# Moving the last sequence's step-size tail from the projection phase into the first scan row, with a reordered scalar-engine projection loop

A Trainium2 kernel in raw Bass, reviewed for correctness before it was run.

## The reference

~~~python
import numpy as np
import jax
import jax.numpy as jnp
def _softmax(x, axis=-1):
    return jax.nn.softmax(x, axis=axis)
def _gelu(x):
    return jax.nn.gelu(x, approximate=True)
def _silu(x):
    return jax.nn.silu(x)
def _sigmoid(x):
    return jax.nn.sigmoid(x)
def _layernorm(x, axis=-1, eps=1e-05):
    m = jnp.mean(x, axis=axis, keepdims=True)
    v = jnp.var(x, axis=axis, keepdims=True)
    return (x - m) / jnp.sqrt(v + eps)
def _scatter_add(tgt, idx, src, axis=0):
    return tgt.at[idx].add(src)
def _segment_sum(src, seg, n):
    return jax.ops.segment_sum(src, seg, n)
kernel_name = 'mk_hybrid_d1_jaxref_r8_45168e'
def setup_inputs(seed: int=0):
    np.random.seed(seed)
    _w = jnp.asarray
    def _L0_attn_a_setup():
        import jax, jax.numpy as jnp
        import numpy as np
        D_MODEL = 128
        D_STATE = 16
        DT_RANK = 64
        DT_MIN = 0.001
        DT_MAX = 0.1
        key = jax.random.key(seed)
        ks = jax.random.split(key, 7)
        B, S = (2, 256)
        return {'x': jax.random.normal(ks[0], (B, S, D_MODEL), jnp.float32), 'w_in': jax.random.normal(ks[1], (D_MODEL, D_MODEL), jnp.float32) / np.sqrt(D_MODEL).astype(np.float32), 'w_x': jax.random.normal(ks[2], (D_MODEL, DT_RANK + 2 * D_STATE), jnp.float32) / np.sqrt(D_MODEL).astype(np.float32), 'w_dt': jax.random.normal(ks[3], (DT_RANK, D_MODEL), jnp.float32) / np.sqrt(DT_RANK).astype(np.float32), 'b_dt': jnp.zeros((D_MODEL,), jnp.float32), 'A_log': jax.random.normal(ks[5], (D_MODEL, D_STATE), jnp.float32) * 0.5, 'Dp': jax.random.normal(ks[6], (D_MODEL,), jnp.float32)}
    _L0_attn_a_in = _L0_attn_a_setup()
    def _L0_attn_b_setup():
        import jax, jax.numpy as jnp
        import numpy as np
        D = 128
        FW = 64
        DEPTH = 2
        E = D * (DEPTH + 1)
        B, L = (2, 512)
        def _fftconv(x_bdl, h, bias_d):
            Lq = x_bdl.shape[-1]
            n = 2 * Lq
            Xf = jnp.fft.rfft(x_bdl, n=n)
            Hf = jnp.fft.rfft(h, n=n) / n
            y = jnp.fft.irfft(Xf * Hf, n=n, norm='forward')[..., :Lq]
            return y + x_bdl * bias_d[:, None]
        key = jax.random.key(seed)
        ks = jax.random.split(key, 12)
        s = lambda k, shape, scale: jax.random.normal(k, shape, dtype=jnp.float32) * scale
        return {'x': jax.random.normal(ks[0], (B, L, D), dtype=jnp.float32), 'w_in': s(ks[1], (D, E), 0.02), 'b_in': jnp.zeros((E,), jnp.float32), 'w_conv': s(ks[2], (E, 1, 3), 0.5), 'b_conv': jnp.zeros((E,), jnp.float32), 'w1': s(ks[3], (3, FW), 0.5), 'b1': jnp.zeros((FW,), jnp.float32), 'w2': s(ks[4], (FW, FW), 0.1), 'b2': jnp.zeros((FW,), jnp.float32), 'w3': s(ks[5], (FW, D), 0.1), 'filt_bias': jax.random.normal(ks[6], (D,), dtype=jnp.float32), 'w_out': s(ks[7], (D, D), 0.02), 'b_out': jnp.zeros((D,), jnp.float32)}
    _L0_attn_b_in = _L0_attn_b_setup()
    def _L0_ffn_setup():
        import jax, jax.numpy as jnp
        import numpy as np
        key = jax.random.key(seed)
        ks = jax.random.split(key, 5)
        B, T, D, E = (4, 256, 128, 8)
        inputs = jax.random.normal(ks[0], (B, T, D), dtype=jnp.float32)
        Wr = jax.random.normal(ks[1], (D, E), dtype=jnp.float32) * 0.02
        br = jnp.zeros((E,), dtype=jnp.float32)
        W1 = jax.random.normal(ks[2], (E, D, D), dtype=jnp.float32) * 0.02
        b1 = jnp.zeros((E, D), dtype=jnp.float32)
        W2 = jax.random.normal(ks[3], (E, D, D), dtype=jnp.float32) * 0.02
        b2 = jnp.zeros((E, D), dtype=jnp.float32)
        return {'inputs': inputs, 'Wr': Wr, 'br': br, 'W1': W1, 'b1': b1, 'W2': W2, 'b2': b2}
    _L0_ffn_in = _L0_ffn_setup()
    _d = {'L0_attn_a_x': _L0_attn_a_in['x'], 'L0_attn_a_w_in': _L0_attn_a_in['w_in'], 'L0_attn_a_w_x': _L0_attn_a_in['w_x'], 'L0_attn_a_w_dt': _L0_attn_a_in['w_dt'], 'L0_attn_a_b_dt': _L0_attn_a_in['b_dt'], 'L0_attn_a_A_log': _L0_attn_a_in['A_log'], 'L0_attn_a_Dp': _L0_attn_a_in['Dp'], 'L0_attn_b_w_in': _L0_attn_b_in['w_in'], 'L0_attn_b_b_in': _L0_attn_b_in['b_in'], 'L0_attn_b_w_conv': _L0_attn_b_in['w_conv'], 'L0_attn_b_b_conv': _L0_attn_b_in['b_conv'], 'L0_attn_b_w1': _L0_attn_b_in['w1'], 'L0_attn_b_b1': _L0_attn_b_in['b1'], 'L0_attn_b_w2': _L0_attn_b_in['w2'], 'L0_attn_b_b2': _L0_attn_b_in['b2'], 'L0_attn_b_w3': _L0_attn_b_in['w3'], 'L0_attn_b_filt_bias': _L0_attn_b_in['filt_bias'], 'L0_attn_b_w_out': _L0_attn_b_in['w_out'], 'L0_attn_b_b_out': _L0_attn_b_in['b_out'], 'L0_ffn_Wr': _L0_ffn_in['Wr'], 'L0_ffn_br': _L0_ffn_in['br'], 'L0_ffn_W1': _L0_ffn_in['W1'], 'L0_ffn_b1': _L0_ffn_in['b1'], 'L0_ffn_W2': _L0_ffn_in['W2'], 'L0_ffn_b2': _L0_ffn_in['b2']}
    _x0 = _d['L0_attn_a_x']
    _d['L0_attn_a_x'] = jax.random.normal(jax.random.fold_in(jax.random.key(seed), 1), (4, 1024, 128), dtype=_x0.dtype)
    del _x0
    return _d
def reference(L0_attn_a_x, L0_attn_a_w_in, L0_attn_a_w_x, L0_attn_a_w_dt, L0_attn_a_b_dt, L0_attn_a_A_log, L0_attn_a_Dp, L0_attn_b_w_in, L0_attn_b_b_in, L0_attn_b_w_conv, L0_attn_b_b_conv, L0_attn_b_w1, L0_attn_b_b1, L0_attn_b_w2, L0_attn_b_b2, L0_attn_b_w3, L0_attn_b_filt_bias, L0_attn_b_w_out, L0_attn_b_b_out, L0_ffn_Wr, L0_ffn_br, L0_ffn_W1, L0_ffn_b1, L0_ffn_W2, L0_ffn_b2):
    def _L0_attn_a_ref(x, w_in, w_x, w_dt, b_dt, A_log, Dp):
        import jax, jax.numpy as jnp
        import numpy as np
        D_MODEL = 128
        D_STATE = 16
        DT_RANK = 64
        DT_MIN = 0.001
        DT_MAX = 0.1
        x_in = jnp.einsum('bsd,de->bse', x, w_in)
        proj = jnp.einsum('bsd,dp->bsp', x_in, w_x)
        dt_low, Bm, Cm = jnp.split(proj, [DT_RANK, DT_RANK + D_STATE], axis=-1)
        dt = jax.nn.softplus(jnp.einsum('bsr,rd->bsd', dt_low, w_dt) + b_dt) * (DT_MAX - DT_MIN) + DT_MIN
        A = -jnp.exp(A_log)
        b, s, d = x.shape
        h0 = jnp.zeros((b, d, D_STATE), x.dtype)
        dt_tm = jnp.swapaxes(dt, 0, 1)
        u_tm = jnp.swapaxes(x_in, 0, 1)
        B_tm = jnp.swapaxes(Bm, 0, 1)
        C_tm = jnp.swapaxes(Cm, 0, 1)
        def step(h, inp):
            dtt, ut, bt, ct = inp
            dA = dtt[:, :, None] * A
            barA = jnp.exp(dA)
            inp_term = jnp.einsum('bdn,bn,bd->bn', dA, bt, ut)
            h = barA * h + inp_term[:, None, :]
            y = jnp.einsum('bdn,bn->bd', h, ct) + Dp * ut
            return (h, y)
        _, ys = jax.lax.scan(step, h0, (dt_tm, u_tm, B_tm, C_tm))
        return jnp.swapaxes(ys, 0, 1)
    def _L0_attn_b_ref(x, w_in, b_in, w_conv, b_conv, w1, b1, w2, b2, w3, filt_bias, w_out, b_out):
        import jax, jax.numpy as jnp
        import numpy as np
        D = 128
        FW = 64
        DEPTH = 2
        E = D * (DEPTH + 1)
        B, L = (2, 512)
        def _fftconv(x_bdl, h, bias_d):
            Lq = x_bdl.shape[-1]
            n = 2 * Lq
            Xf = jnp.fft.rfft(x_bdl, n=n)
            Hf = jnp.fft.rfft(h, n=n) / n
            y = jnp.fft.irfft(Xf * Hf, n=n, norm='forward')[..., :Lq]
            return y + x_bdl * bias_d[:, None]
        _, Lx, Dm = x.shape
        u = (x @ w_in + b_in).transpose(0, 2, 1)
        u = jax.lax.conv_general_dilated(u, w_conv, window_strides=(1,), padding=[(2, 2)], feature_group_count=u.shape[1], dimension_numbers=('NCH', 'OIH', 'NCH'))
        u = (u + b_conv[None, :, None])[..., :Lx]
        streams = [u[:, i * Dm:(i + 1) * Dm, :] for i in range(DEPTH + 1)]
        t = jnp.linspace(0.0, 1.0, Lx)
        pos = jnp.tile(t[:, None], (1, 3))
        hmlp = jax.nn.silu(pos @ w1 + b1)
        hmlp = jax.nn.silu(hmlp @ w2 + b2)
        filters = hmlp @ w3 * jnp.exp(-t[:, None] * jnp.abs(filt_bias)[None, :])
        v = streams[-1]
        for i in range(DEPTH - 1):
            v = v * streams[i]
            v = _fftconv(v, filters[i], filt_bias)
        out = (v * streams[0]).transpose(0, 2, 1) @ w_out + b_out
        return out
    def _L0_ffn_ref(inputs, Wr, br, W1, b1, W2, b2):
        import jax, jax.numpy as jnp
        import numpy as np
        B, T, D = inputs.shape
        E = Wr.shape[1]
        x = inputs.reshape(B * T, D)
        N = x.shape[0]
        C = N // E
        logits = x @ Wr + br
        probs = jax.nn.softmax(logits, axis=-1)
        gate = jnp.max(probs, axis=-1, keepdims=True)
        idx = jnp.argmax(probs, axis=-1)
        mask = jax.nn.one_hot(idx, E, dtype=jnp.float32)
        pos = (jnp.cumsum(mask, axis=0) * mask).astype(jnp.int32)
        mask = mask * (pos < C).astype(jnp.float32)
        mask_flat = jnp.sum(mask, axis=-1, keepdims=True)
        gate = gate * mask_flat
        combine = (gate * mask_flat * jax.nn.one_hot(idx, E, dtype=jnp.float32))[..., None] * jax.nn.one_hot(pos, C, dtype=jnp.float32)
        dispatch = combine
        expert_in = jnp.einsum('nd,nec->ecd', x, dispatch)
        h = jax.nn.relu(jnp.einsum('ecd,edf->ecf', expert_in, W1) + b1[:, None, :])
        eo = jnp.einsum('ecf,efd->ecd', h, W2) + b2[:, None, :]
        out = jnp.einsum('ecd,nec->nd', eo, combine)
        return out.reshape(B, T, D)
    x = L0_attn_a_x
    x = x + _L0_attn_a_ref(_layernorm(x, axis=-1), L0_attn_a_w_in, L0_attn_a_w_x, L0_attn_a_w_dt, L0_attn_a_b_dt, L0_attn_a_A_log, L0_attn_a_Dp)
    x = x + _L0_ffn_ref(_layernorm(x, axis=-1), L0_ffn_Wr, L0_ffn_br, L0_ffn_W1, L0_ffn_b1, L0_ffn_W2, L0_ffn_b2)
    x = x + _L0_attn_b_ref(_layernorm(x, axis=-1), L0_attn_b_w_in, L0_attn_b_b_in, L0_attn_b_w_conv, L0_attn_b_b_conv, L0_attn_b_w1, L0_attn_b_b1, L0_attn_b_w2, L0_attn_b_b2, L0_attn_b_w3, L0_attn_b_filt_bias, L0_attn_b_w_out, L0_attn_b_b_out)
    x = x + _L0_ffn_ref(_layernorm(x, axis=-1), L0_ffn_Wr, L0_ffn_br, L0_ffn_W1, L0_ffn_b1, L0_ffn_W2, L0_ffn_b2)
    return x
_drawn_inputs = setup_inputs
def setup_inputs(seed=0):
    import zlib
    import numpy as np
    out = dict(_drawn_inputs(seed))
    spreads = {'L0_attn_a_b_dt': (0.0, 0.1),
     'L0_attn_b_b_in': (0.0, 0.1),
     'L0_attn_b_b_conv': (0.0, 0.1),
     'L0_attn_b_b1': (0.0, 0.1),
     'L0_attn_b_b2': (0.0, 0.1),
     'L0_attn_b_b_out': (0.0, 0.1),
     'L0_ffn_br': (0.0, 0.1),
     'L0_ffn_b1': (0.0, 0.1),
     'L0_ffn_b2': (0.0, 0.1)}
    factors = {}
    for name, (base, spread) in spreads.items():
        noise = np.random.default_rng([zlib.crc32(name.encode()), seed]).standard_normal(out[name].shape)
        drawn = base * np.exp(spread * noise) if base else spread * noise
        out[name] = jnp.asarray(drawn.astype(out[name].dtype))
    for name, factor in factors.items():
        out[name] = (out[name] * factor).astype(out[name].dtype)
    return out
~~~

## The kernel before

This version passed the check below.

Parts that the change does not touch are left out, as marked.

~~~python
from contextlib import ExitStack
import numpy as np
import concourse.bass as bass
from concourse import mybir
F32 = mybir.dt.float32
BF16 = mybir.dt.bfloat16
I32 = mybir.dt.int32
ALU = mybir.AluOpType
ACT = mybir.ActivationFunctionType
AX = mybir.AxisListType.X
P = 128
BATCH, SEQ, D = 4, 1024, 128
TOKENS = BATCH * SEQ
TILES = TOKENS // P
BT = SEQ // P
HALF = SEQ // 2
HT = HALF // P
STATES = 16
RANK = 64
GROUP = P // STATES
GROUPS = D // GROUP
PARTS = 3
QUARTER = 32
QG = QUARTER // GROUP
EXPERTS = 8
CAP = TOKENS // EXPERTS
TAPS = 3
FW = 64
DT_MIN, DT_MAX = 0.001, 0.1
EPS = 1e-5
WIDE = D + 1
PREPARED = 16 * (3 * BATCH + 3)
C_ID, C_FLIP, C_TRI = 0, P, 2 * P
C_SEL = 3 * P
C_RED = C_SEL + QG * P
C_RANK = C_RED + QG * QUARTER
C_TOKEN = C_RANK + EXPERTS
C_SLOT = C_TOKEN + TILES
C_END = C_SLOT + TILES
# ... lines 40 to 55 left out
CREDIT = 2 * GROUPS
class Plan:
    ENGINES = ("sync", "tensor", "vector", "scalar", "gpsimd")
# ... lines 59 to 63 left out
    def sb(self, name, shape, dt=F32):
        return self.memory.enter_context(self.nc.sbuf_tensor(name, shape, dt))
    def dma_sem(self, name):
        return self.ctx.enter_context(self.nc.semaphore(name))
# ... lines 68 to 75 left out
    def run(self):
        with self.nc.Block() as block:
            for name in self.ENGINES:
                def program(eng, name=name):
                    for s in self.owned[name]:
                        eng.sem_inc(s, CREDIT)
                    for stage in self.stages[name]:
                        stage(eng)
                {"sync": block.sync, "tensor": block.tensor, "vector": block.vector, "scalar": block.scalar,
                 "gpsimd": block.gpsimd}[name](program)
def need(eng, sem, count):
# ... lines 87 to 91 left out
def build(nc, t):
    with ExitStack() as ctx:
        ps = ctx.enter_context(nc.psum_tensor("ps", [P, 8 * HALF], F32))
        plan = Plan(nc, ctx, ctx)
        m = {"x": plan.sb("x", [P, TOKENS]),
# ... lines 97 to 103 left out
             "slots": [nc.dram_tensor(f"slots{i}", (2 * TOKENS, WIDE), F32).ap() for i in range(2)],
             "answers": nc.dram_tensor("answers", (2 * TOKENS, D), F32).ap(),
             "steps": nc.dram_tensor("steps", (P, BATCH * PARTS * SEQ), BF16).ap(),
             "taps": nc.dram_tensor("taps", (1, 4 * P), F32).ap()}
        with ExitStack() as early:
            plan.memory = early
            m["prepared"] = plan.dma_sem("prepared")
# ... lines 111 to 117 left out
def project(plan, ps, m, t):
# ... lines 119 to 130 left out
    stats, moments = sb("in_stats", [P, 2, HT, 6]), sb("in_moments", [P, 2, HT, 2])
    spread, rstd = sb("in_spread", [P, 2, HT]), sb("in_rstd", [P, 2, HT])
    m["scratch"] = scratch = sb("scratch", [P, 3 * SEQ])
    xn, xn_t, abs_z = (scratch[:, i * SEQ:(i + 1) * SEQ].rearrange("p (q s) -> p q s", q=2) for i in range(3))
    a_neg = sb("a_neg", [P, STATES])
    a_range = sb("a_range", [P, P])
    a_p = sb("a_p", [P, GROUPS])
    m["scale_p"], m["bias_p"] = scale_p, bias_p = sb("scale_p", [P, GROUPS]), sb("bias_p", [P, GROUPS])
    m["sel"], m["red"] = sb("sel", [P, QG * P], BF16), sb("red", [P, QG * QUARTER])
    part, rest = sb("part", [P, PARTS * SEQ], BF16), sb("rest", [P, SEQ])
    dtu = sb("dtu", [P, SEQ])
    m["stack"] = stack = sb("stack", [PARTS * QUARTER, QUARTER // GROUP, TOKENS], BF16)
    x_in = [plan.dma_sem(f"x_in{b}") for b in range(BATCH)]
    weights_in, ident_in, consts_in, a_in = (plan.dma_sem(n) for n in ("weights_in", "ident_in", "consts_in", "a_in"))
    steps_out = plan.dma_sem("steps_out")
    m["stacked"] = stacked = [plan.dma_sem(f"stacked{b}") for b in range(BATCH)]
    zero_made, half_made, rstd_done, rest_done = plan.sems("gpsimd", "zero_made half_made rstd_done rest_done")
    moments_done, xn_ready, z_taken, a_made, sp_done, dtu_done, lo_done, inp_done = plan.sems(
        "vector", "moments_done xn_ready z_taken a_made sp_done dtu_done lo_done inp_done")
    fold_psum, xt_psum, z_psum, u_psum, b_psum, c_psum, q_psum = plan.sems(
        "tensor", "fold_psum xt_psum z_psum u_psum b_psum c_psum q_psum")
    fold_done, xt_ready, abs_done, u_taken, b_taken, c_taken, exp_done, a_exp, ln_done, hi_done, mid_done = plan.sems(
        "scalar", "fold_done xt_ready abs_done u_taken b_taken c_taken exp_done a_exp ln_done hi_done mid_done")
    parts_free = plan.sem("sync", "parts_free")
    @plan.on("sync")
    def _(sp):
        for b in range(BATCH):
            sp.dma_start(x[:, b * SEQ:(b + 1) * SEQ].rearrange("p (i d) -> p i d", d=D),
                         t["x"][b:b + 1, :, :].rearrange("b (i p) d -> p (b i) d", p=P)).then_inc(x_in[b], 16)
        sp.dma_start(a_neg[:, :], t["a_A_log"]).then_inc(a_in, 16)
        sp.dma_start(a_p[:, :], t["a_A_log_p"]).then_inc(a_in, 16)
        sp.dma_start(m["skip"][:, :], t["a_Dp"].rearrange("(d o) -> d o", o=1)).then_inc(m["skip_in"], 16)
        sp.dma_start(m["w_r"][:, :], t["f_Wr"]).then_inc(m["prepared"], 16)
        sp.dma_start(m["b_r"][:, :], t["f_br"].rearrange("(o e) -> o e", o=1).broadcast_to([P, EXPERTS])).then_inc(m["prepared"], 16)
        need(sp, zero_made, 1)
        def clear(dst, b):
            wide = dst.shape[1]
            sp.dma_start(dst[b * SEQ:(b + 1) * SEQ, :].rearrange("(p j) d -> p (j d)", p=P),
                         zero[:, 0:BT * wide]).then_inc(m["prepared"], 16)
        sp.dma_start(m["taps"][:, :], zero[0:1, 0:4 * P]).then_inc(m["prepared"], 16)
        for b in range(BATCH):
            need(sp, lo_done, b + 1)
            sp.dma_start(m["steps"][:, b * PARTS * SEQ:(b + 1) * PARTS * SEQ], part[:, :]).then_inc(steps_out, 16)
            sp.wait_ge(steps_out, b * 16 + 16)
            sp.sem_inc(parts_free, 1)
            for a in range(PARTS):
                sp.dma_start(stack[a * QUARTER:(a + 1) * QUARTER, :, b * SEQ:(b + 1) * SEQ],
                             m["steps"][:, (b * PARTS + a) * SEQ:(b * PARTS + a + 1) * SEQ].rearrange(
                                 "(q r) s -> r q s", r=QUARTER)).then_inc(stacked[b], 16)
# ... lines 180 to 184 left out
    def _(pool):
# ... lines 186 to 199 left out
        deviation(1)
        with pool.Fori(1, BATCH - 1) as b:
            for q in range(2):
                need(pool, moments_done, b * 2 + (q + 3))
# ... lines 204 to 209 left out
    def _(act):
# ... lines 211 to 223 left out
        act.copy(w_z[:, :], ps[:, 4 * HALF:4 * HALF + D]).then_inc(fold_done, 1)
        def logarithm(b):
            need(act, exp_done, b * 2 + 2)
            cols = bass.ds(b * SEQ, SEQ)
            act.activation(exp_z[:, cols], exp_z[:, cols], ACT.Ln, bias=1.0).then_inc(ln_done, 1)
        def first_part(b):
            need(act, sp_done, b + 1)
            need(act, parts_free, b)
            act.copy(part[:, 0:SEQ], sp_all[:, bass.ds(b * SEQ, SEQ)]).then_inc(hi_done, 1)
        def second_part(b):
            need(act, rest_done, b + 1)
            act.copy(part[:, SEQ:2 * SEQ], rest[:, :]).then_inc(mid_done, 1)
        def tokens(b):
            for q in range(2):
                need(act, xt_psum, b * 2 + (q + 1))
                need(act, c_psum, b * 2 + q - 1)
                act.copy(xn_t[:, q, :], bank(ps, q)).then_inc(xt_ready, 1)
        def projections(b, q):
            cols = bass.ds(b * SEQ + q * HALF, HALF)
            need(act, z_psum, b * 2 + (q + 1))
            act.activation(abs_z[:, q, :], bank(ps, 2), ACT.Abs, bias=b_dt[:, 0:1]).then_inc(abs_done, 1)
            need(act, u_psum, b * 2 + (q + 1))
            act.copy(u[:, cols], bank(ps, 3)).then_inc(u_taken, 1)
            need(act, b_psum, b * 2 + (q + 1))
            act.copy(inp[:, cols], bank(ps, 4)).then_inc(b_taken, 1)
            need(act, c_psum, b * 2 + (q + 1))
            act.copy(c_rows[:, cols], bank(ps, 5)).then_inc(c_taken, 1)
        def exponentials(b):
            for q in range(2):
                need(act, abs_done, b * 2 + (q + 1))
                act.activation(exp_z[:, bass.ds(b * SEQ + q * HALF, HALF)], abs_z[:, q, :], ACT.Exp,
                               scale=-1.0).then_inc(exp_done, 1)
        tokens(0)
        projections(0, 0)
        projections(0, 1)
        exponentials(0)
        act.wait_ge(a_in, 32)
        act.activation(a_neg[:, :], a_neg[:, :], ACT.Exp)
        act.activation(a_p[:, :], a_p[:, :], ACT.Exp).then_inc(a_exp, 1)
        with act.Fori(1, BATCH) as b:
            logarithm(b - 1)
            tokens(b)
            projections(b, 0)
            first_part(b - 1)
            projections(b, 1)
            second_part(b - 1)
            exponentials(b)
        logarithm(BATCH - 1)
        first_part(BATCH - 1)
        second_part(BATCH - 1)
    @plan.on("vector")
    def _(dve):
        def statistics_of(b, q):
            for i in range(HT):
                dve.bn_stats(stats[:, q, i, :], x[:, bass.ds(b * SEQ + (q * HT + i) * D, D)])
            dve.drain()
            for i in range(HT):
                dve.bn_aggr(moments[:, q, i, :], stats[:, q, i, :])
            dve.drain()
            dve.tensor_scalar(spread[:, q, :], moments[:, q, :, 1], EPS, None, ALU.add).then_inc(moments_done, 1)
        def normalize(b, q):
            need(dve, rstd_done, b * 2 + (q + 1))
            need(dve, xt_psum, b * 2 + q - 1)
            for i in range(HT):
                last = dve.tensor_scalar(xn[:, q, i * D:(i + 1) * D], x[:, bass.ds(b * SEQ + (q * HT + i) * D, D)],
                                         moments[:, q, i, 0:1], rstd[:, q, i:i + 1], ALU.subtract, ALU.mult)
            last.then_inc(xn_ready, 1)
        def positive(b, q):
            need(dve, abs_done, b * 2 + (q + 1))
            dve.tensor_scalar(sp_all[:, bass.ds(b * SEQ + q * HALF, HALF)], bank(ps, 2), b_dt[:, 0:1], 0.0,
                              ALU.add, ALU.max).then_inc(z_taken, 1)
        def softplus(b):
            cols = bass.ds(b * SEQ, SEQ)
            dve.drain()
            need(dve, ln_done, b + 1)
            dve.tensor_tensor(sp_all[:, cols], sp_all[:, cols], exp_z[:, cols], ALU.add).then_inc(sp_done, 1)
        def step_times_u(b):
# ... lines 301 to 304 left out
            dve.scalar_tensor_tensor(out=dtu[:, :], in0=sp_all[:, cols], scalar=DT_MIN / (DT_MAX - DT_MIN), in1=u[:, cols],
                                     op0=ALU.add, op1=ALU.mult).then_inc(dtu_done, 1)
        def third_part(b):
            need(dve, mid_done, b + 1)
            dve.tensor_tensor(part[:, 2 * SEQ:], rest[:, :], part[:, SEQ:2 * SEQ], ALU.subtract).then_inc(lo_done, 1)
        def input_rows(b):
            cols = bass.ds(b * SEQ, SEQ)
            need(dve, q_psum, b + 1)
# ... lines 313 to 333 left out
        rep = a_neg[:, :].rearrange("p (n o) -> p n o", o=1).broadcast_to([P, STATES, GROUP])
        dve.tensor_scalar(a_range[:, :].rearrange("p (n j) -> p n j", j=GROUP), rep, DT_MAX - DT_MIN, None,
                          ALU.mult).then_inc(a_made, 1)
        dve.wait_ge(x_in[2], 16)
        dve.wait_ge(x_in[3], 16)
        with dve.Fori(1, BATCH - 1) as b:
            statistics_of(b + 1, 0)
            softplus(b - 1)
            positive(b, 0)
            step_times_u(b - 1)
            normalize(b + 1, 0)
            statistics_of(b + 1, 1)
            positive(b, 1)
            normalize(b + 1, 1)
            third_part(b - 1)
            input_rows(b - 1)
        softplus(BATCH - 2)
        step_times_u(BATCH - 2)
        positive(BATCH - 1, 0)
        positive(BATCH - 1, 1)
        third_part(BATCH - 2)
        input_rows(BATCH - 2)
        softplus(BATCH - 1)
        step_times_u(BATCH - 1)
        third_part(BATCH - 1)
        input_rows(BATCH - 1)
    @plan.on("tensor")
    def _(pe):
        pe.wait_ge(ident_in, 16)
        pe.wait_ge(weights_in, 16 * 4)
        pe.transpose(ps[:, 0:D], w_in[:, :], ident).then_inc(fold_psum, 1)
        need(pe, fold_done, 1)
        rep = lambda a: a.rearrange("p (n o) -> p n o", o=1).broadcast_to([P, STATES, GROUP])
        pe.matmul(ps[0:RANK, HALF:HALF + D], w_x[:, 0:RANK], w_in_t[:, :], start=True, stop=True)
        pe.matmul(ps[:, 2 * HALF:2 * HALF + P], w_in_t[:, :], rep(w_x[:, RANK:RANK + STATES]), start=True, stop=True)
        pe.matmul(ps[:, 3 * HALF:3 * HALF + P], w_in_t[:, :], rep(w_x[:, RANK + STATES:]), start=True,
                  stop=True).then_inc(fold_psum, 1)
        need(pe, fold_done, 2)
        pe.matmul(ps[:, 4 * HALF:4 * HALF + D], w_low[:, :], w_dt[:, :], start=True, stop=True).then_inc(fold_psum, 1)
        need(pe, fold_done, 3)
        def transpose(b, q):
            need(pe, xn_ready, b * 2 + (q + 1))
            need(pe, xt_ready, b * 2 + q - 1)
            for i in range(HT):
                last = pe.transpose(ps[:, q * HALF + i * P:q * HALF + (i + 1) * P], xn[:, q, i * D:(i + 1) * D], ident)
            last.then_inc(xt_psum, 1)
        def products(b, q):
            need(pe, xt_ready, b * 2 + (q + 1))
            for w, at, full, taken in ((w_z, 2, z_psum, z_taken), (w_in, 3, u_psum, u_taken),
                                       (w_b, 4, b_psum, b_taken), (w_c, 5, c_psum, c_taken)):
                need(pe, taken, b * 2 + q)
                pe.matmul(bank(ps, at), w[:, :], xn_t[:, q, :], start=True, stop=True).then_inc(full, 1)
        def step_products(b):
            need(pe, dtu_done, b + 1)
            need(pe, inp_done, b)
            for q in range(2):
                last = pe.matmul(bank(ps, 6 + q), a_range[:, :], dtu[:, q * HALF:(q + 1) * HALF], start=True, stop=True)
            last.then_inc(q_psum, 1)
        for q in range(2):
            transpose(0, q)
        for q in range(2):
            products(0, q)
        with pe.Fori(1, BATCH) as b:
            for q in range(2):
                transpose(b, q)
            products(b, 0)
            step_products(b - 1)
            products(b, 1)
        step_products(BATCH - 1)
ON_DVE = (1, 3, 6, 12, 14)
SLOTS = [u % 3 for u in range(GROUPS - 1)] + [1]
QUARTERS = D // QUARTER
LAG = 7
LAST_SUM = (GROUPS - 1 + LAG) % GROUPS
AHEAD = 1
def before(u, same):
    j = u - 1
    while not same(j % GROUPS):
        j -= 1
    return j
def upto(u, on_dve):
    mine = [v for v in range(GROUPS) if (v in ON_DVE) == on_dve]
    return (u // GROUPS) * len(mine) + sum(1 for v in mine if v <= u % GROUPS)
def scan(plan, ps, m, t):
    x, const, u_all = m["x"], m["const"], m["u"]
    inp, c_rows, sel, red, stack = m["inp"], m["c_rows"], m["sel"], m["red"], m["stack"]
    ident = const[:, C_ID:C_ID + P]
    h = m["states"]
    y_t = m["scratch"][:, 0:SEQ]
    skip, skip_in = m["skip"], m["skip_in"]
    warm = plan.sb("warm", [P, 1])
    dt_psum, summed, y_psum = plan.sems("tensor", "dt_psum summed y_psum")
    decay_ready = plan.sem("scalar", "decay_ready")
    scanned, prod_dve, y_taken, x_added, row_moments = plan.sems("vector", "scanned prod_dve y_taken x_added row_moments")
    prod_pool, row_pow = plan.sems("gpsimd", "prod_pool row_pow")
    n_dve, n_pool = len(ON_DVE), GROUPS - len(ON_DVE)
    group = lambda u: QG * (u % QUARTERS) + u // QUARTERS
    slot = lambda u: bank(ps, 2 * SLOTS[u], 2)
    def need_products(eng, b, u):
        need(eng, prod_dve, b * n_dve + upto(u, True))
        need(eng, prod_pool, b * n_pool + upto(u, False))
    @plan.on("tensor")
    def _(pe):
        def broadcast(b, u):
            need(pe, scanned, b * GROUPS + before(u, lambda v: SLOTS[v] == SLOTS[u]) + 1)
            g = group(u)
            for q in range(2):
                last = pe.matmul(bank(ps, 2 * SLOTS[u] + q), sel[0:PARTS * QUARTER, (g % QG) * P:(g % QG + 1) * P],
                                 stack[:, g // QG, bass.ds(b * SEQ + q * HALF, HALF)], start=True, stop=True)
            last.then_inc(dt_psum, 1)
        def state_sum(b, r, q):
            need_products(pe, b, QUARTERS * r + QUARTERS - 1)
            if r == 0:
                need(pe, x_added, 2 * b + (q - 1))
            for c in range(QUARTERS):
                last = pe.matmul(ps[c * QUARTER:(c + 1) * QUARTER, (6 + q) * HALF:(7 + q) * HALF],
                                 red[:, r * QUARTER:(r + 1) * QUARTER],
                                 h[:, (QUARTERS * r + c) * SEQ + q * HALF:(QUARTERS * r + c) * SEQ + (q + 1) * HALF],
                                 start=r == 0, stop=r == QG - 1)
            last.then_inc(summed, 1)
        def back_to_tokens(b, q):
            need(pe, y_taken, 2 * b + (q + 1))
            for i in range(q * HT, (q + 1) * HT):
                last = pe.transpose(ps[:, 6 * HALF + i * P:6 * HALF + (i + 1) * P], y_t[:, i * P:(i + 1) * P], ident)
            last.then_inc(y_psum, 1)
        def row(b, behind):
            for u in range(GROUPS):
                broadcast(b, u)
                r, late = divmod(u - LAG - QUARTERS + 1, QUARTERS)
                if u - LAST_SUM - 2 in (0, 1) and behind:
                    back_to_tokens(b - 1, u - LAST_SUM - 2)
                if late in (0, 1) and (r >= 0 or behind):
                    state_sum(b if r >= 0 else b - 1, r % QG, late)
        for b in range(BATCH):
            pe.wait_ge(m["stacked"][b], 16 * PARTS)
            if b == 0:
                row(0, False)
        with pe.Fori(1, BATCH) as b:
            row(b, True)
        for r in range(QG):
            for q in range(2):
                if QUARTERS * r + QUARTERS - 1 + LAG + q >= GROUPS:
                    state_sum(BATCH - 1, r, q)
        for q in range(2):
            back_to_tokens(BATCH - 1, q)
    @plan.on("scalar")
    def _(act):
        act.activation(warm[:, :], m["bias_p"][:, 0:1], ACT.Exp)
        with act.Fori(0, BATCH) as b:
            for u in range(GROUPS):
                need(act, dt_psum, b * GROUPS + (u + 1))
                act.activation(slot(u), slot(u), ACT.Exp, scale=m["scale_p"][:, group(u):group(u) + 1],
                               bias=m["bias_p"][:, group(u):group(u) + 1]).then_inc(decay_ready, 1)
    def multiply(eng, done, b, u):
        need(eng, scanned, b * GROUPS + (u + 1))
        if eng is plan.nc.gpsimd:
            alone(plan, eng, "gpsimd")
        eng.tensor_tensor(h[:, u * SEQ:(u + 1) * SEQ], h[:, u * SEQ:(u + 1) * SEQ], c_rows[:, bass.ds(b * SEQ, SEQ)],
                          ALU.mult).then_inc(done, 1)
    @plan.on("vector")
    def _(dve):
        dve.wait_ge(skip_in, 16)
        def take_sums(b, q):
            need(dve, summed, 2 * QG * b + (2 * QG - 1 + q))
            dve.scalar_tensor_tensor(out=y_t[:, q * HALF:(q + 1) * HALF], in0=u_all[:, bass.ds(b * SEQ + q * HALF, HALF)],
                                     scalar=skip[:, 0:1], in1=bank(ps, 6 + q), op0=ALU.mult, op1=ALU.add).then_inc(y_taken, 1)
        def add_to_x(b, q):
            need(dve, y_psum, 2 * b + (q + 1))
            cols = bass.ds(b * SEQ + q * HALF, HALF)
            dve.tensor_tensor(x[:, cols], x[:, cols], bank(ps, 6 + q), ALU.add).then_inc(x_added, 1)
        def row(b, behind):
            for u in range(GROUPS):
                need(dve, decay_ready, b * GROUPS + (u + 1))
                need(dve, summed, 2 * (b * QG + ((u - GROUPS) // QUARTERS + 1)))
                dve.tensor_tensor_scan(h[:, u * SEQ:(u + 1) * SEQ], slot(u), inp[:, bass.ds(b * SEQ, SEQ)], 0.0,
                                       ALU.mult, ALU.add).then_inc(scanned, 1)
                if u - 1 in ON_DVE:
                    multiply(dve, prod_dve, b, u - 1)
                step = u + AHEAD - LAST_SUM
                if behind and step in (0, 1):
                    take_sums(b - 1, step)
                if behind and step in (2, 3):
                    add_to_x(b - 1, step - 2)
                if behind and step in (4, 5):
                    dve.drain()
                    statistics(dve, m, 0, b - 1, (step - 4) * HT, HT).then_inc(row_moments, 1)
        row(0, False)
        with dve.Fori(1, BATCH) as b:
            row(b, True)
        for q in range(2):
            take_sums(BATCH - 1, q)
        for q in range(2):
            add_to_x(BATCH - 1, q)
            dve.drain()
            statistics(dve, m, 0, BATCH - 1, q * HT, HT)
    @plan.on("gpsimd")
    def _(pool):
        with pool.Fori(0, BATCH) as b:
            for u in range(GROUPS):
                if u not in ON_DVE:
                    multiply(pool, prod_pool, b, u)
        need(pool, row_moments, 2 * (BATCH - 1))
        deviations(pool, m, 0, 0, BATCH - 1, row_pow, 1)
def late_memory(plan, m, t):
    sb = plan.sb
    for name, shape, dt in (
# ... lines 540 to 544 left out
            ("total", [P, BT], F32), ("gate", [P, 2, BT], F32), ("cum", [P, BT, EXPERTS], F32), ("pos", [P, BT], F32),
            ("kept", [P, BT], F32), ("inside", [P, BT], F32), ("row", [P, BT], F32), ("offset", [P, BT], F32),
            ("weight", [P, TILES], F32), ("put", [P, 2, BT], I32),
            ("e_w1", [P, 4, D], F32), ("e_w2", [P, 4, D], F32), ("home", [P, EXPERTS, HT], I32), ("unfilled", [P, HT], F32), ("rows", [P, 4, HT, WIDE], F32), ("rows_t", [P, 2, HALF], F32),
# ... lines 549 to 571 left out
class Router:
    TRANSPOSED, LOGITS, COUNTS = 0, 6, 7
    def __init__(self, plan, ps, m, tr):
        self.plan, self.ps, self.m, self.tr = plan, ps, m, tr
        self.moments = plan.sem("vector", "r_moments")
        self.rstd = plan.sem("gpsimd", "r_rstd")
        self.exp, self.gated = plan.sems("scalar", "r_exp r_gated")
        self.logit_psum, self.count_psum = plan.sems("tensor", "r_logit_psum r_count_psum")
        self.normal, self.logit_read, self.below, self.hot, self.gate, self.placed = plan.sems(
            "vector", "r_normal r_logit_read r_below r_hot r_gate r_placed")
        self.put_done = [plan.dma_sem(f"put{b}") for b in range(BATCH)]
    def scattered(self, n):
# ... lines 584 to 600 left out
    def logits(self, pe, n):
        self.tr.need_copy(pe, "r", n)
        need(pe, self.logit_read, n)
        for i in range(BT):
            last = pe.matmul(self.ps[:, self.LOGITS * HALF + i * EXPERTS:self.LOGITS * HALF + (i + 1) * EXPERTS],
                             self.m["rx_t"][:, n % 2, i * P:(i + 1) * P], self.m["w_r"][:, :], start=True, stop=True)
        last.then_inc(self.logit_psum, 1)
    def choose(self, dve, n):
        m, q = self.m, n % 2
        wide = lambda a: a.rearrange("p (i o) -> p i o", o=1).broadcast_to([P, BT, EXPERTS])
        same = lambda a: a.rearrange("p (o e) -> p o e", o=1).broadcast_to([P, BT, EXPERTS])
        rank = same(m["const"][:, C_RANK:C_RANK + EXPERTS])
        need(dve, self.logit_psum, n + 1)
# ... lines 614 to 638 left out
    def count(self, pe, n):
# ... lines 640 to 642 left out
        counts = self.ps[:, at:at + BT * EXPERTS]
        pe.matmul(counts, m["tri"][:, :], m["onehot"][:, q, :, :].rearrange("p i e -> p (i e)"), start=True, stop=False)
        for i in range(BT - 1):
            pe.matmul(self.ps[:, at + (i + 1) * EXPERTS:at + BT * EXPERTS], m["ones"][:, :],
                      m["onehot"][:, q, i:i + 1, :].broadcast_to([P, BT - 1 - i, EXPERTS]), start=False, stop=False)
        pe.matmul(counts, m["ones"][:, :], m["prior"][:, q:q + 1, :].broadcast_to([P, BT, EXPERTS]),
                  start=False, stop=True).then_inc(self.count_psum, 1)
    def place(self, dve, n):
        m, q, b = self.m, n % 2, n % BATCH
# ... lines 652 to 666 left out
        dve.drain()
        dve.scalar_tensor_tensor(out=m["row"][:, :], in0=m["first"][:, q, :], scalar=-float(CAP), in1=m["inside"][:, :],
                                 op0=ALU.mult, op1=ALU.add)
        dve.tensor_tensor(m["weight"][:, b * BT:(b + 1) * BT], m["kept"][:, :], m["gate"][:, q, :], ALU.mult)
        dve.drain()
        dve.scalar_tensor_tensor(out=m["offset"][:, :], in0=m["row"][:, :], scalar=float(EXPERTS * CAP), in1=token,
                                 op0=ALU.add, op1=ALU.subtract)
        dve.drain()
# ... lines 675 to 695 left out
class Transposer:
    def __init__(self, plan, ps, m, order):
        self.ps, self.m, self.order = ps, m, order
        self.full, self.left = plan.sem("tensor", "tr_full"), plan.sem("scalar", "tr_left")
    def at(self, who, n):
        return 2 * (self.order.index((who, n)) + 1) if n >= 0 else 0
    def transpose(self, pe, who, n, src, ready, first):
        at = self.at(who, n)
        for i in range(BT):
            if i % HT == 0:
                need(pe, self.left, at - 3 + i // HT)
            need(pe, ready, first + (i if who != "v" else 0))
            last = pe.transpose(self.ps[:, i * P:(i + 1) * P], src[:, i * D:(i + 1) * D], self.m["const"][:, C_ID:C_ID + P])
            if i % HT == HT - 1:
                last.then_inc(self.full, 1)
    def copy(self, act, who, n, dst):
        at = self.at(who, n)
# ... lines 713 to 717 left out
class Experts:
    ROWS, HIDDEN, REPLY = 0, 2, 4
    PAIRS = EXPERTS // 2
    def __init__(self, plan, ps, m, t, router):
        self.plan, self.ps, self.m, self.t, self.router = plan, ps, m, t, router
        self.rows_psum, self.hidden_psum, self.reply_psum = plan.sems("tensor", "e_rows_psum e_hidden_psum e_reply_psum")
        self.rows_t, self.hidden = plan.sems("scalar", "e_rows_t e_hidden")
        self.reply, self.home = plan.sems("vector", "e_reply e_home")
# ... lines 726 to 741 left out
    def sync(self, sp, layer):
# ... lines 743 to 748 left out
        for pair in range(2, self.PAIRS):
            self.load_rows(sp, layer, pair)
            self.load_weights(sp, layer, pair)
    def tensor(self, pe, layer):
        m, ps, ident = self.m, self.ps, self.m["const"][:, C_ID:C_ID + P]
        turn = layer * (EXPERTS // 4) + 1
        with pe.Fori(0, EXPERTS // 4) as c:
            def transpose(i):
# ... lines 757 to 759 left out
                for j in range(HT):
                    last = pe.transpose(ps[:, at + j * P:at + (j + 1) * P], m["rows"][:, i, j, 0:D], ident)
                last.then_inc(self.rows_psum, 1)
            def first(i):
                e = c * 4 + (layer * EXPERTS + i)
# ... lines 765 to 768 left out
                pe.matmul(bank(ps, self.HIDDEN + i % 2), m["e_w1"][:, i, :], m["rows_t"][:, i % 2, :], start=True,
                          stop=True).then_inc(self.hidden_psum, 1)
            def second(i):
                e = c * 4 + (layer * EXPERTS + i)
# ... lines 773 to 775 left out
                for j in range(HT):
                    last = pe.matmul(ps[:, at + j * D:at + (j + 1) * D], m["hidden"][:, i % 2, j * P:(j + 1) * P],
                                     m["e_w2"][:, i, :], start=True, stop=True)
                last.then_inc(self.reply_psum, 1)
            transpose(0)
            for i in range(4):
# ... lines 782 to 785 left out
    def scalar(self, act, layer):
# ... lines 787 to 789 left out
        with act.Fori(0, EXPERTS // 4) as c:
# ... lines 791 to 802 left out
            for i in range(4):
                hide(i)
                if i < 3:
                    rows(i + 1)
    def vector(self, dve, layer):
        m, ps = self.m, self.ps
        if layer == 0:
# ... lines 810 to 835 left out
class Answers:
# ... lines 837 to 846 left out
    def add(self, dve, layer, b):
        m = self.m
        dve.wait_ge(self.got[b], (layer + 1) * 16)
        for i in range(BT):
            tile = b * BT + i
            last = dve.scalar_tensor_tensor(out=m["x"][:, tile * D:(tile + 1) * D], in0=m["back"][:, b, i * D:(i + 1) * D],
                                            scalar=m["weight"][:, tile:tile + 1], in1=m["x"][:, tile * D:(tile + 1) * D],
                                            op0=ALU.mult, op1=ALU.add)
        last.then_inc(self.added, 1)
class Conv:
    U0, Y, U2, OUT = 2, 2, 4, 4
    PAD = TAPS - 1
# ... lines 859 to 891 left out
    def filter_sync(self, sp):
        taps = self.m["taps"]
        need(sp, self.mlp, 5)
        sp.dma_start(taps[:, P - 1:2 * P - 1], self.row[:, 2, :]).then_inc(self.taps_out, 16)
        sp.wait_ge(self.taps_out, 16)
        shifted = bass.AP(tensor=taps.tensor, offset=taps.offset, ap=[[1, P], [1, 2 * P]])
# ... lines 898 to 901 left out
    def filter_tensor(self, pe):
        at = lambda i: slice((2 + i) * HALF, (2 + i) * HALF + 1)
        pe.wait_ge(self.weights_in, self.n_weights)
        need(pe, self.cleared, 1)
        pe.matmul(self.ps[0:FW, at(0)], self.w1[:, :], self.time0[:, :], start=True, stop=True).then_inc(self.mlp_psum, 1)
        need(pe, self.mlp, 2)
        pe.matmul(self.ps[0:FW, at(1)], self.w2[:, :], self.col[:, 0, 3:4], start=True, stop=True).then_inc(self.mlp_psum, 1)
        need(pe, self.mlp, 4)
        pe.matmul(self.ps[0:1, 4 * HALF:4 * HALF + D], self.col[:, 1, 3:4], self.w3[:, :], start=True, stop=True).then_inc(self.mlp_psum, 1)
    def toeplitz_tensor(self, pe):
        pe.wait_ge(self.taps_in, 16)
        pe.matmul(self.ps[:, 5 * HALF:5 * HALF + 2 * P], self.m["const"][:, C_FLIP:C_FLIP + P], self.flipped[:, :], start=True,
                  stop=True).then_inc(self.flip_psum, 1)
    def filter_scalar(self, act):
        act.wait_ge(self.weights_in, self.n_weights)
        act.activation(self.row[:, 1, :], self.row[:, 0, :], ACT.Abs).then_inc(self.row_abs, 1)
        for layer in range(2):
            need(act, self.mlp, 2 * layer + 1)
            act.activation(self.col[:, layer, 1:2], self.col[:, layer, 0:1], ACT.Exp, scale=-1.0).then_inc(self.mlp_exp, 1)
        need(act, self.row_abs, 1)
        act.activation(self.row[:, 1, :], self.row[:, 1, :], ACT.Exp, scale=-0.0).then_inc(self.mlp_exp, 1)
    def toeplitz_scalar(self, act):
        need(act, self.flip_psum, 1)
        act.copy(self.toep[:, :], self.ps[:, 5 * HALF:5 * HALF + 2 * P]).then_inc(self.toep_done, 1)
    def filter_vector(self, dve):
# ... lines 927 to 938 left out
        need(dve, self.mlp_psum, 3)
        dve.tensor_tensor(self.row[:, 2, :], self.ps[0:1, 4 * HALF:4 * HALF + D], self.row[:, 1, :], ALU.mult).then_inc(self.mlp, 1)
    def normalize(self, act, b):
        need(act, self.rstd, b + 1)
# ... lines 943 to 952 left out
    def streams(self, pe, b):
        for s, at in enumerate((self.U0, self.U2)):
# ... lines 955 to 958 left out
            for q in range(2):
                self.tr.need_copy(pe, "c", b, q)
                last = pe.matmul(bank(self.ps, at + q), self.w_in[:, s, :], self.xt[:, b % 2, q * HALF:(q + 1) * HALF],
                                 start=True, stop=True)
            last.then_inc(self.u_psum, 1)
    def take_streams(self, act, b):
        q = b % 2
# ... lines 966 to 977 left out
    def taps(self, dve, b):
        q = b % 2
        for j in range(1, TAPS):
            for s in range(2):
# ... lines 982 to 986 left out
                if j == TAPS - 1:
                    last.then_inc(self.s_done, 1)
            if j < TAPS - 1:
                dve.drain()
# ... lines 991 to 1007 left out
    def long_conv(self, pe, b):
# ... lines 1009 to 1011 left out
        for h in range(2):
# ... lines 1013 to 1015 left out
            for j, tiles in steps:
                y0, t0, n = (j, 0, tiles) if tiles else (j + 1, 1, 1)
                last = pe.matmul(self.ps[:, self.Y * HALF + y0 * P:self.Y * HALF + (y0 + n) * P],
                                 self.vt[:, b % 2, j * D:(j + 1) * D], self.toep[:, t0 * P:(t0 + n) * P],
                                 start=j == first, stop=(j, tiles) == steps[-1])
        last.then_inc(self.y_psum, 1)
    def gate_y(self, dve, b):
        q = b % 2
# ... lines 1024 to 1030 left out
    def output(self, pe, b):
# ... lines 1032 to 1034 left out
        for i in range(BT):
            last = pe.matmul(self.ps[:, self.OUT * HALF + i * D:self.OUT * HALF + (i + 1) * D], self.z[:, b % 2, i * P:(i + 1) * P],
                             self.w_out[:, :], start=True, stop=True)
        last.then_inc(self.o_psum, 1)
    def add(self, dve, b):
        x = self.m["x"][:, b * SEQ:(b + 1) * SEQ]
# ... lines 1041 to 1139 left out
def kernel(**inputs):
# ... lines 1141 to 1152 left out
    for n, v in a.items():
        v = np.ascontiguousarray(v)
        arrays["in_" + n] = v
        t[n] = nc.dram_tensor("in_" + n, v.shape, mybir.dt.from_np(v.dtype), kind="ExternalInput").ap()
    t["out"] = nc.dram_tensor("out", (BATCH, SEQ, D), F32, kind="ExternalOutput").ap()
# ... lines 1158 to 1160 left out
~~~

## The change

The projection phase ended with a serial tail for sequence 3: splitting the step sizes into three bf16 parts, the step products on the tensor engine and the input rows on the vector engine. None of this is needed to start scanning sequence 0. The change therefore stores these calls in `m["late"]` per engine and issues them between the first units of scan row 0. On the scalar engine it also copies the next sequence's transposed tokens before the exponentials and takes the logarithm right after them, so the tensor engine gets its operands sooner.

~~~diff
--- before.py
+++ after.py
@@ -151,8 +151,9 @@
         "tensor", "fold_psum xt_psum z_psum u_psum b_psum c_psum q_psum")
     fold_done, xt_ready, abs_done, u_taken, b_taken, c_taken, exp_done, a_exp, ln_done, hi_done, mid_done = plan.sems(
         "scalar", "fold_done xt_ready abs_done u_taken b_taken c_taken exp_done a_exp ln_done hi_done mid_done")
     parts_free = plan.sem("sync", "parts_free")
+    m["late"] = late = {}
     @plan.on("sync")
     def _(sp):
         for b in range(BATCH):
             sp.dma_start(x[:, b * SEQ:(b + 1) * SEQ].rearrange("p (i d) -> p i d", d=D),
@@ -259,19 +260,23 @@
         exponentials(0)
         act.wait_ge(a_in, 32)
         act.activation(a_neg[:, :], a_neg[:, :], ACT.Exp)
         act.activation(a_p[:, :], a_p[:, :], ACT.Exp).then_inc(a_exp, 1)
-        with act.Fori(1, BATCH) as b:
-            logarithm(b - 1)
-            tokens(b)
+        tokens(1)
+        logarithm(0)
+        def second_row_on(b, last=False):
             projections(b, 0)
             first_part(b - 1)
             projections(b, 1)
             second_part(b - 1)
+            if not last:
+                tokens(b + 1)
             exponentials(b)
-        logarithm(BATCH - 1)
-        first_part(BATCH - 1)
-        second_part(BATCH - 1)
+            logarithm(b)
+        with act.Fori(1, BATCH - 1) as b:
+            second_row_on(b)
+        second_row_on(BATCH - 1, last=True)
+        late["scalar"] = {1: lambda: first_part(BATCH - 1), 3: lambda: second_part(BATCH - 1)}
     @plan.on("vector")
     def _(dve):
         def statistics_of(b, q):
             for i in range(HT):
@@ -354,10 +359,9 @@
         third_part(BATCH - 2)
         input_rows(BATCH - 2)
         softplus(BATCH - 1)
         step_times_u(BATCH - 1)
-        third_part(BATCH - 1)
-        input_rows(BATCH - 1)
+        late["vector"] = {3: lambda: third_part(BATCH - 1), 4: lambda: input_rows(BATCH - 1)}
     @plan.on("tensor")
     def _(pe):
         pe.wait_ge(ident_in, 16)
         pe.wait_ge(weights_in, 16 * 4)
@@ -398,9 +402,9 @@
                 transpose(b, q)
             products(b, 0)
             step_products(b - 1)
             products(b, 1)
-        step_products(BATCH - 1)
+        late["tensor"] = {3: lambda: step_products(BATCH - 1)}
 ON_DVE = (1, 3, 6, 12, 14)
 SLOTS = [u % 3 for u in range(GROUPS - 1)] + [1]
 QUARTERS = D // QUARTER
 LAG = 7
@@ -457,8 +461,10 @@
                 last = pe.transpose(ps[:, 6 * HALF + i * P:6 * HALF + (i + 1) * P], y_t[:, i * P:(i + 1) * P], ident)
             last.then_inc(y_psum, 1)
         def row(b, behind):
             for u in range(GROUPS):
+                if not behind and u in m["late"]["tensor"]:
+                    m["late"]["tensor"][u]()
                 broadcast(b, u)
                 r, late = divmod(u - LAG - QUARTERS + 1, QUARTERS)
                 if u - LAST_SUM - 2 in (0, 1) and behind:
                     back_to_tokens(b - 1, u - LAST_SUM - 2)
@@ -478,13 +484,18 @@
             back_to_tokens(BATCH - 1, q)
     @plan.on("scalar")
     def _(act):
         act.activation(warm[:, :], m["bias_p"][:, 0:1], ACT.Exp)
-        with act.Fori(0, BATCH) as b:
+        def row(b, behind):
             for u in range(GROUPS):
+                if not behind and u in m["late"]["scalar"]:
+                    m["late"]["scalar"][u]()
                 need(act, dt_psum, b * GROUPS + (u + 1))
                 act.activation(slot(u), slot(u), ACT.Exp, scale=m["scale_p"][:, group(u):group(u) + 1],
                                bias=m["bias_p"][:, group(u):group(u) + 1]).then_inc(decay_ready, 1)
+        row(0, False)
+        with act.Fori(1, BATCH) as b:
+            row(b, True)
     def multiply(eng, done, b, u):
         need(eng, scanned, b * GROUPS + (u + 1))
         if eng is plan.nc.gpsimd:
             alone(plan, eng, "gpsimd")
@@ -502,8 +513,10 @@
             cols = bass.ds(b * SEQ + q * HALF, HALF)
             dve.tensor_tensor(x[:, cols], x[:, cols], bank(ps, 6 + q), ALU.add).then_inc(x_added, 1)
         def row(b, behind):
             for u in range(GROUPS):
+                if not behind and u in m["late"]["vector"]:
+                    m["late"]["vector"][u]()
                 need(dve, decay_ready, b * GROUPS + (u + 1))
                 need(dve, summed, 2 * (b * QG + ((u - GROUPS) // QUARTERS + 1)))
                 dve.tensor_tensor_scan(h[:, u * SEQ:(u + 1) * SEQ], slot(u), inp[:, bass.ds(b * SEQ, SEQ)], 0.0,
                                        ALU.mult, ALU.add).then_inc(scanned, 1)
~~~

## The check

The check is the build for the chip, then a run in the instruction-level simulator with its race detector on. The run must end, and the outputs must be finite and agree with the reference within bounds. The ways it can end:

A. it passes
B. a data race: two accesses to the same memory (SBUF, PSUM or DRAM) that nothing orders, a PSUM bank conflict among them
C. a semaphore race: a wait that different increments can meet, or an increment or clear that is not ordered with a wait and can change what the wait sees
D. deadlock or hang: instructions wait on each other for ever, whether the build finds the cycle, the simulator stops, or the run times out
E. NaN or inf turns up in an output or on the way
F. wrong values: finite, but they differ from the reference by more than the check allows
G. a read of memory that was never written or still holds another tile's data, or an access out of bounds
H. the build refuses the kernel: no space, an operand or instruction that the hardware rules do not allow, or a check of the builder such as low-precision accumulation
I. the chip stops the program with an error

## The review, before the run

**PSUM banks 2 to 5 at the hand-over (riskiest).** In the projection, `products` fills banks 2, 3, 4 and 5 for z, u, B and C. ACT reads all four in `projections`, and DVE reads bank 2 again in `positive`. PE waits only for the previous turn: `need(pe, taken, b * 2 + q)`. For (3,1) that is count 7. The eighth `z_taken`, `u_taken`, `b_taken` and `c_taken` are never awaited inside `products`.

Before the change, the next PE work was `step_products(BATCH - 1)`, with `need(pe, dtu_done, b + 1)`, that is 4. That increment follows `softplus(3)`, which waits for `ln_done` 4. `logarithm(3)` comes after every ACT projection copy, and `positive(3,1)` precedes `softplus(3)` on DVE. So this one wait covered all readers of banks 2 to 5.

Now the call runs at u = 3, after `broadcast(0,0)`, `broadcast(0,1)` and `broadcast(0,2)`. Those have two guards:
- `pe.wait_ge(m["stacked"][b], 16 * PARTS)` with b = 0 depends on `lo_done` 1, far earlier than sequence 3.
- `need(pe, scanned, b * GROUPS + before(...) + 1)`: `SLOTS[15]` is 1, so for u = 1 `before` gives -1 and the count is 0. For u = 0 it is -4 + 1 = -3, and for u = 2 it is -2 + 1 = -1. The credit alone meets all three.

Bank by bank:
- u = 0 writes banks 0 and 1. Their last readers are `tokens(3)`, and `products(3,q)` waited for `xt_ready` 7 and 8. Safe.
- u = 1 writes banks 2 and 3. Readers are Abs(3,1), `positive(3,1)` and the u copy(3,1). Nothing orders them.
- u = 2 writes banks 4 and 5. Readers are the B and C copies(3,1). Nothing orders them.

Timing may often let the readers win, because the B and C matmuls and `broadcast(0,0)` sit in between. No semaphore enforces it. It is a write against a read of the same bytes, and also two engines on one bank. The PSUM page of the Trainium skill says hardware does not arbitrate this and raises a collision error.

**Banks 6 and 7.** `step_products(3)` writes at PE u = 3, and `input_rows(3)` reads at DVE u = 4. The first `state_sum` in row 0 is at u = 10 and needs `prod_dve` for unit 3. That multiply is issued after `input_rows(3)` on DVE. Safe.

**Deadlock.**
- ACT u = 1 `first_part(3)` needs `sp_done` 4 and `parts_free` 3, both from earlier work.
- The gpsimd `rest` for sequence 3 appears to need `hi_done` 4.
- ACT u = 3 needs `rest_done` 4, then DVE u = 3 needs `mid_done` 4.
- Units 0 to 2 need none of these, and PE waits for `stacked[3]` only after row 0. No cycle.

**Reordered ACT loop.** `tokens(b + 1)` needs `xt_psum` 2b+3 and 2b+4. PE transposes those once `normalize(b + 1, ·)` has run, which precedes `third_part(b - 1)` on DVE. `xn_t` reuse is held by `c_psum` 2b+1 and 2b+2. `abs_z` is consumed by `exponentials(b)` before `projections(b + 1, ·)`. The trips are 1, 2 and then the explicit 3, so every increment still happens four or eight times.

**`part`, `rest`, `dtu`.** `parts_free` still guards `part`, and `third_part(3)` follows `second_part(3)`. PE reads `dtu` at u = 3 and nothing writes it later.

**State buffer.** If `sp_all` shares `states`, its sequence-3 columns would be reached no earlier than unit 3. That scan is issued after `third_part(3)`, which follows all their readers.

**Closures.** Each engine's `late` entry is set in its own projection stage, before its scan stage. Rows with `behind` true skip it.

**Numerics and shapes** are unchanged.

Least trust: `broadcast(0, 1)` and `broadcast(0, 2)` in row 0.

A 8%, B 82%, C 1%, D 2%, E 1%, F 4%, G 1%, H 0.5%, I 0.5%.

Forecast: B

## The result

The version failed with a data race.

~~~text
PsumBankConflict: PSUM bank conflict (core 0): Activation READ(ps) and the earlier PE WRITE(ps) both use PSUM bank 2, partitions 0-31, and nothing orders them: the earlier instruction is PE instruction #78 and engine Activation is only synchronized with PE instructions through #72. Two engines may not access one 2048-byte PSUM bank within the same 32-partition quadrant at the same time, reads included and whether or not their bytes overlap (here partitions 0-127 on PE and 0-127 on Activation): the bank is one single-ported RAM per partition and the hardware does not arbitrate. On trn2 the NEFF runs to completion and NRT reports TRAINIUM_NC_ERROR_TYPE_PSUM_COLLISION (NRT_EXEC_COMPLETED_WITH_ERR, code 1004), a colliding read can return corrupted data and a colliding Activation or DVE write is mostly dropped; measured for every pairing of a PE write, an Activation read or write and a DVE read or write in one block, clean across quadrants and across banks. Order the two with a semaphore wait, or put them on different banks. (neuron-cc's scheduler fences such pairs, in a pass concourse does not run; Tile serializes the accesses to each PSUM bank.)
Prior Instruction I-217 :  PE Matmult wait:S[scanned]>=32 out=[dt.float32@ps_set+1024:[[4096, 128], [1, 512]]] in=[dt.bfloat16@stack_set+4096:[[16384, 96], [1, 512]], dt.bfloat16@sel_set:[[512, 96], [1, 128]]] start_tensor_calc=True stop_tensor_calc=True tile_size=(128, 128) tile_position=(0, 0) 
Current Instruction I-1376 : ACT Activation wait:S[z_psum]>=40 out=[dt.float32@scratch_set+2560:[[3072, 128], [1, 512]]] in=[dt.float32@ps_set+1024:[[4096, 128], [1, 512]], dt.float32@b_dt_set:[[1, 128], [1, 1]], 1, 0] func=ActivationFunctionType.Abs  update:S[abs_done]++1
~~~

## The repair

A later version passed the same check. Against the failing version:

~~~diff
--- before.py
+++ after.py
@@ -218,19 +218,19 @@
         need(act, fold_psum, 1)
         act.copy(w_in_t[:, :], ps[:, 0:D]).then_inc(fold_done, 1)
         need(act, fold_psum, 2)
         act.copy(w_low[:, :], ps[0:RANK, HALF:HALF + D])
         act.copy(w_b[:, :], ps[:, 2 * HALF:2 * HALF + P])
         act.copy(w_c[:, :], ps[:, 3 * HALF:3 * HALF + P]).then_inc(fold_done, 1)
         need(act, fold_psum, 3)
         act.copy(w_z[:, :], ps[:, 4 * HALF:4 * HALF + D]).then_inc(fold_done, 1)
         def logarithm(b):
-            need(act, exp_done, b * 2 + 2)
+            act.drain()
             cols = bass.ds(b * SEQ, SEQ)
             act.activation(exp_z[:, cols], exp_z[:, cols], ACT.Ln, bias=1.0).then_inc(ln_done, 1)
         def first_part(b):
             need(act, sp_done, b + 1)
             need(act, parts_free, b)
             act.copy(part[:, 0:SEQ], sp_all[:, bass.ds(b * SEQ, SEQ)]).then_inc(hi_done, 1)
         def second_part(b):
             need(act, rest_done, b + 1)
             act.copy(part[:, SEQ:2 * SEQ], rest[:, :]).then_inc(mid_done, 1)
@@ -397,18 +397,20 @@
             transpose(0, q)
         for q in range(2):
             products(0, q)
         with pe.Fori(1, BATCH) as b:
             for q in range(2):
                 transpose(b, q)
             products(b, 0)
             step_products(b - 1)
             products(b, 1)
+        need(pe, c_taken, 2 * BATCH)
+        need(pe, z_taken, 2 * BATCH)
         late["tensor"] = {3: lambda: step_products(BATCH - 1)}
 ON_DVE = (1, 3, 6, 12, 14)
 SLOTS = [u % 3 for u in range(GROUPS - 1)] + [1]
 QUARTERS = D // QUARTER
 LAG = 7
 LAST_SUM = (GROUPS - 1 + LAG) % GROUPS
 AHEAD = 1
 def before(u, same):
     j = u - 1
~~~

## Which parts matter

Each of these was run through the same check:

- only the part of the repair at lines 227 to 227 (from `need(act, exp_done, b * 2 + 2)`) of the failing version: failed with a data race, as before
- only the part of the repair at lines 406 to 406 (from `late["tensor"] = {3: lambda: step_products(BATCH - 1)}`) of the failing version: passed the check

## Why

**The fault.** The change moved `step_products(BATCH - 1)` from before the scan to unit 3 of row 0, through `late["tensor"] = {3: lambda: step_products(BATCH - 1)}`. Its waits `need(pe, dtu_done, b + 1)` and `need(pe, inp_done, b)` went with it, and no other wait on PE before the broadcasts covered the last projection reads.

Inside `products`, `need(pe, taken, b * 2 + q)` reaches count 7 at most, in the turn (3,1). The eighth `z_taken`, `u_taken`, `b_taken` and `c_taken` are never awaited there.

In the older version, `dtu_done` 4 stood behind all the readers. It follows `softplus(3)`, which waits for `ln_done` 4. On ACT, `logarithm(3)` comes after every projection copy. On DVE, `positive(3,1)` comes before `softplus(3)`.

**The message, counted out.**
- `GROUPS` is 16, so `CREDIT` is 32.
- The PE instruction waits for `S[scanned]>=32`, which is count 0. `SLOTS[15]` is 1, so `before` gives -1 for u = 1, and -1 + 1 = 0. The credit alone meets this wait.
- The stack offset 4096 is index 1 of the middle dimension, which is `group(1) // QG`. The output offset 1024 is the start of bank 2. This is `broadcast(0, 1)` with q = 0.
- The ACT instruction waits for `S[z_psum]>=40`, which is 32 + 8, so b = 3, q = 1. Its output offset 2560 is the second half of `abs_z`. This is the `ACT.Abs` of `projections(3, 1)`.
- Activation is synchronized with PE through #72. If that is the z matmul of (3,1), then u, B and C are #73 to #75, the two matmuls of `broadcast(0, 0)` are #76 and #77, and the write is #78. The gap fits exactly.

PE therefore ran on into the scan and wrote bank 2 with nothing placing that write after ACT's read of z. By the same reading of the code, `positive(3,1)` on bank 2, the u copy on bank 3, and the B and C copies on banks 4 and 5 were equally unguarded. The run stopped at the first conflict, so these were not reported.

**What repairs it.** The lines inserted at 406 are enough. With that part alone the check passed:

`need(pe, c_taken, 2 * BATCH)`
`need(pe, z_taken, 2 * BATCH)`

They stand after the projection loop and before any broadcast. The C copy of (3,1) is the last of ACT's four reads in that turn, so `c_taken` 8 covers the Abs, u, B and C reads through ACT's order. `z_taken` 8 covers `positive(3,1)` on DVE. This is a cure: the write now really follows the reads.

They also hold back `broadcast(0, 0)`, which uses banks 0 and 1 and did not need it. Placing the waits just before the u = 1 broadcast should be enough too; not run.

**What has nothing to do with it.** Replacing `need(act, exp_done, b * 2 + 2)` by `act.drain()` in `logarithm` orders ACT with itself only. Alone it failed with a data race as before, and the check passed without it.

**Not settled.** Whether one of the two waits alone would pass was not run. The race report also does not say by how much PE ran ahead, nor what values would have come out.

## On a chip

Yes, it could do harm. The PSUM page of the Trainium skill says the hardware does not arbitrate a PE write against a ScalarE access in one bank and quadrant: the run ends with status 1004 and colliding reads mostly get wrong data. From the code, if the broadcast lands wholly before the Abs, the Abs reads scan products in place of z even without a collision; how often either happens on a chip is not shown.

## The review in hindsight

The review was right in letter and place. The deciding step was to ask what the moved `need(pe, dtu_done, b + 1)` had been ordering besides its own operand. It then worked out every remaining guard with numbers: the turn (3,1) waits for count 7 only, and the `scanned` counts for u = 0, 1 and 2 are -3, 0 and -1, which the credit meets. It named bank 2, the Abs of (3,1) and `broadcast(0, 1)`, which are the two instructions in the message.

One remark is weaker: "Timing may often let the readers win, because the B and C matmuls and `broadcast(0,0)` sit in between." It counted only PE's delay. On ACT, `second_row_on` puts `first_part(b - 1)`, with two waits and a copy of `SEQ` columns, between `projections(b, 0)` and `projections(b, 1)`, so the Abs can be late as well. The tool lists the PE write as the earlier access. The remark did not affect the forecast, since the review rested it on the missing semaphore.

## What to carry to other kernels

When a call is moved later on an engine, list everything its waits were ordering, not only its own operands: a wait for one result can be the only thing that keeps the next phase off PSUM banks still being read. At a phase border, check that the last turn's "taken" counts are awaited, directly or through another wait, by the engine that writes those banks next and before it writes them, because a loop whose turns wait for the previous turn alone does not wait for its last one. Where semaphores start with a credit, work out the first trips' counts; a count of zero or less waits for none of the counted work.
